# A change to a kernel

A Trainium2 kernel in raw Bass. Each change is traced through the code before it is run; then its result is given, and at the end why.

## The inputs

From the reference program:

~~~python
kernel_name = 'mk_adj_resnorm_d4_adj_64_e7ca5b'
~~~

The reference program's inputs, by name, type and shape:

~~~text
x: float32 [8192, 64]
adj: float32 [8192, 8192]
L0_gnn_t: float32 [1]
L0_gnn_B: float32 [64, 64]
L0_gnn_W1: float32 [65, 256]
L0_gnn_b1: float32 [256]
L0_gnn_W2: float32 [256, 64]
L0_gnn_b2: float32 [64]
L1_gnn_weights: float32 [4, 64, 64]
L1_gnn_bias: float32 [64]
L2_gnn_W: float32 [128, 64]
L2_gnn_b: float32 [64]
L3_gnn_weight: float32 [64, 64]
L3_gnn_bias: float32 [64]
~~~

## The kernel

This version passes the check below. Parts that the changes do not touch are left out, as marked.

~~~python
import math
from collections import namedtuple
import concourse.bass as bass
from concourse import mybir
from concourse.alu_op_type import AluOpType as ALU
Pair = namedtuple("Pair", "c k r kind I J pr opens closes first_of_block")
def block_of(k, r, NB):
    return NB - 1 - r if k % 2 else r
def sweep_groups(k, NB):
    blocks = [block_of(k, r, NB) for r in range(NB)]
    out = []
    if k == 1:
        for r in range(NB):
            single, older = ("S", r, blocks[r:]), ("P", r, blocks[:r])
            out += [single] if r == 0 else [single, older] if r < 3 else [older, single]
        return out
    if k < 5:
        order = "D2 D1 D0 D3 D4 P1 D5 P2 D6 P3 D7 P4 P5 P6 P7"
    else:
        order = "D2 D1 D0 D3 D4 P1 D5 P2 P3 D6 P4 D7 P5 P6 P7"
    for name in order.split():
        r = int(name[1:])
        out.append((name[0], r, [blocks[r]] if name[0] == "D" else blocks[:r]))
    return out
def graph_layers(nc, at, x_rows, x_cols, t_col, b_t, w1, w1_t, b1_c, w2, bias_rows, l1_w, l2_w, l3_w,
                 ident, rank_mats, drop, out):
    f32, f32r, bf16 = mybir.dt.float32, mybir.dt.float32r, mybir.dt.bfloat16
    ACT = mybir.ActivationFunctionType
    AX = mybir.AxisListType.X
    P = 128
    D = x_cols.shape[0]
    N = x_cols.shape[1]
    BLK = 1024
    NB = N // BLK
    G = N // P
    Q = BLK // P
    NP = 4
    NR = 6
    NH = 3
    NW = 4
    HALF = 512
    HID = w1.shape[1]
    HC = HID // P
    EPS = 1e-5
    L2_EPS = 1e-12
    CUT = 100
    MARK = 256
    LN2 = math.log(2.0)
    SCALE = float(2 ** (127 - CUT))
    at_off = [nc.sbuf_base]
    def place(name, shape, dt, at_byte=None):
        size = 2 if dt == bf16 else 4
        for n in shape[1:]:
            size *= n
        off = (at_off[0] + 31) // 32 * 32 if at_byte is None else at_byte
        if at_byte is None:
            at_off[0] = off + size
        return nc.alloc_sbuf_tensor_at(name, shape, dt, offset=off), off
    T, T_at = place("T", [P, G, 2, 2, D], f32r)
    SV, SV_at = place("SV", [P, N], f32)
    O, _ = place("O", [P, G, D], f32)
# ... lines 62 to 65 left out
    TT, _ = place("TT", [D, BLK], f32, UT_at)
    OT, _ = place("OT", [P, BLK], f32, UT_at)
    ST1, GS_at = place("ST1", [P, Q, 2, D], f32r)
    ST = [place("ST0", [P, Q, 2, D], f32r, UT_at)[0], ST1]
    TX, _ = place("TX", [D + 1, BLK], f32, GS_at)
    hT, hT_at = place("hT", [P, HC, BLK], f32)
    xr, _ = place("xr", [P, Q, D], f32, hT_at)
    sq, _ = place("sq", [P, Q, D], f32, hT_at + 4 * Q * D)
    xo, _ = place("xo", [P, Q, D], f32, hT_at + 8 * Q * D)
    l1w_sb, _ = place("l1w_sb", [P, 4, D], f32, hT_at)
# ... lines 76 to 83 left out
    pick1, _ = place("pick1", [P, D + 1], f32)
# ... lines 85 to 88 left out
    l2w_sb, _ = place("l2w_sb", [D + 1, 2 * D], f32)
    l2wb, _ = place("l2wb", [P, D], f32)
    l3w_sb, _ = place("l3w_sb", [D, D], f32)
    both, _ = place("both", [P, D], f32)
    rank_b, _ = place("rank_b", [P, 2, P], bf16)
    bias, _ = place("bias", [P, 4, D], f32)
    RS, _ = place("RS", [P, G], f32)
    RD, _ = place("RD", [P, G], f32)
    st1, _ = place("st1", [P, Q], f32)
    st2, _ = place("st2", [P, Q], f32)
    st3, _ = place("st3", [P, Q], f32)
    w_bias, _ = place("w_bias", [P, 1], f32)
    spare, _ = place("spare", [P, 1], f32)
    S, _ = place("S", [P, G, 2 * D], f32r, SV_at)
    block_bytes = Q * 4 * D * 4
    M, _ = place("M", [P, Q, BLK], bf16, T_at + 6 * block_bytes)
    Wf, _ = place("Wf", [P, NW, BLK], f32r, T_at + 4 * block_bytes)
    assert at_off[0] <= nc.sbuf_usable_end, (at_off, nc.sbuf_usable_end)
    sem = nc.alloc_semaphore
    raw_in = [sem(f"raw_in{s}") for s in range(NR)]
    hi_done, lo_done = sem("hi_done"), sem("lo_done")
    hi_used, pair_done = sem("hi_used"), sem("pair_done")
    sv_act, sv_dve = sem("sv_act"), sem("sv_dve")
    ut_act, ut_dve = sem("ut_act"), sem("ut_dve")
    comb_done, psf_free = sem("comb_done"), sem("psf_free")
    h_done, tanh_done = sem("h_done"), sem("tanh_done")
    x_done, tp_done, tt_done, w_done = sem("x_done"), sem("tp_done"), sem("tt_done"), sem("w_done")
    xo_done, tpx_done, tx_done = sem("xo_done"), sem("tpx_done"), sem("tx_done")
    var_ready, sd_ready = sem("var_ready"), sem("sd_ready")
    v_done, t_init, res_done = sem("v_done"), sem("t_init"), sem("res_done")
    shi_done, s_done = sem("shi_done"), sem("s_done")
    st_done = sem("st_done")
    mix_done, mix_used = sem("mix_done"), sem("mix_used")
    dve_chain, pool_chain = sem("dve_chain"), sem("pool_chain")
    c_x, c_bias = [sem(f"c_x{b}") for b in range(NB)], sem("c_bias")
    c_hid, c_rest, c_w, c_xc = sem("c_hid"), sem("c_rest"), sem("c_w"), sem("c_xc")
    pool_ready, const_ready = sem("pool_ready"), sem("const_ready")
    half = [sem(f"half{h}") for h in range(2)]
    rank_done, wt_done, weigh_done = sem("rank_done"), sem("wt_done"), sem("weigh_done")
    ot_done, rows_done, rows_used = sem("ot_done"), sem("rows_done"), sem("rows_used")
    out_ready, out_all = sem("out_ready"), sem("out_all")
    ACC = [nc.alloc_psum_tensor(f"ACC{a}", [P, BLK], f32) for a in range(2)]
    PSF = nc.alloc_psum_tensor("PSF", [P, Q, P], f32)
    PST = nc.alloc_psum_tensor("PST", [P, BLK], f32)[:]
    PSF_flat = PSF[:].rearrange("p q n -> p (q n)")
    def ph(slot):
        return slice(D * slot, D * slot + D)
    def u_slot(k):
        return (k - 1) % 2
    def cols(I):
        return slice(I * BLK, (I + 1) * BLK)
    def gs(I):
        return slice(I * Q, (I + 1) * Q)
    pairs, acc_of, group_end, row_end, group_order = [], {}, {}, {}, []
    turn = 0
    for k in range(1, 6):
        for kind, r, blocks in sweep_groups(k, NB):
            acc_of[k, kind, r] = turn % 2
            turn += 1
            for J in blocks:
                for pr in range(NP):
                    pairs.append(Pair(len(pairs), k, r, kind, block_of(k, r, NB), J, pr,
                                      J == blocks[0] and pr == 0, J == blocks[-1] and pr == NP - 1, pr == 0))
            group_order.append((k, kind, r))
            group_end[k, kind, r] = row_end[k, r] = pairs[-1].c
    n_pairs = len(pairs)
    last_use = {(p.k, p.J): p.c for p in pairs}
    n_all = n_pairs + NB * NB * NP
# ... lines 157 to 164 left out
    def due(engine, c, step, k, r):
        at_c[engine].setdefault(c, []).append((step, k, r))
    due("DVE", 8, "consts", 1, 0)
    due("PE", 12, "mix", 1, 0)
    due("DVE", 16, "mixed", 1, 0)
    due("DVE", group_end[4, "D", 1], "one", 4, 0)
    for b in range(1, NB):
        due("DVE", (b - 1) * NP, "t_init", 0, b)
    for r in range(NB):
        c = row_end[1, r] - 16
        due("PE", c, "hid0", 1, r)
# ... lines 176 to 178 left out
    for k, kind, r in group_order:
# ... lines 180 to 217 left out
        elif r < NB - 1:
# ... lines 219 to 222 left out
                due("DVE", c + 2, "sum", k, r)
            due("PE", c + 2, "comb", k, r)
            due("DVE", c + 5, "fin_a", k, r)
            due("ACT", c + 7, "root", k, r)
            due("DVE", c + 7, "fin_b", k, r)
            due("ACT", c + 10, "root", k, r)
            due("DVE", c + 10, "fin_c", k, r)
            due("PE", c + 11, "tp", k, r)
            due("ACT", c + 14, "tt", k, r)
            due("PE", c + 16, "l3w", k, r)
            due("ACT", c + 20, "s_hi", k, r)
            due("DVE", c + 19, "s_lo", k, r)
        else:
            due("DVE", c - 3, "whole", k, r)
            due("PE", c - 2, "tpx", k, r)
            due("ACT", c, "tx", k, r)
            due("DVE", c + 1, "sum", k, r)
            due("PE", c + 3, "comb", k, r)
            due("DVE", c + 7, "fin_a", k, r)
            due("ACT", c + 5, "root", k, r)
            due("DVE", c + 10, "fin_b", k, r)
            due("ACT", c + 8, "root", k, r)
            due("DVE", c + 13, "fin_c", k, r)
            due("PE", c + 11, "tp", k, r)
            due("ACT", c + 12, "tt", k, r)
            due("PE", c + 13, "l3w", k, r)
            due("ACT", c + 14, "s_hi", k, r)
            due("DVE", c + 18, "s_lo", k, r)
    for I in range(NB - 1):
        c = n_pairs + (I + 1) * NP * NB - 1
        due("ACT", c + 2, "ot", 6, I)
        due("PE", c + 4, "rows", 6, I)
        due("DVE", c + 8, "out_a", 6, I)
        due("DVE", c + 9, "out_b", 6, I)
        due("DVE", c + 10, "out_c", 6, I)
        due("DVE", c + 11, "out_d", 6, I)
    def steps(engine, c):
        return at_c[engine].get(c, ())
    def numbered(engine, *names):
        count = {}
        for c in sorted(at_c[engine]):
            for step, k, r in at_c[engine][c]:
                if step in names:
                    count[step, k, r] = len(count) + 1
        return count
    act_sv = numbered("ACT", "diag", "keep")
    dve_sv = numbered("DVE", "diag", "sum")
    act_st = numbered("ACT", "st")
    d_turn = {(k, r): n for n, (k, kind, r) in enumerate(key for key in group_order if key[1] == "D")}
    d_end = {n: group_end[k, "D", r] for (k, r), n in d_turn.items()}
    act_ut = numbered("ACT", "ut")
    dve_ut = numbered("DVE", "ut")
    combs = numbered("PE", "comb")
    psf_put = numbered("PE", "comb", "w02", "l3w")
    psf_got = numbered("DVE", "fin_a", "res", "s_lo")
    assert [key[1:] for key in psf_put] == [key[1:] for key in psf_got]
    tps, whole_no = numbered("PE", "tp"), numbered("DVE", "whole")
    pst_turn = numbered("PE", "tp", "tpx")
    def sv_kept(k, I):
        return act_sv["keep", k, block_of(k, I, NB)]
    def readers(k, kind, r):
        if k == 1:
            kept = [(sv_act, act_sv["keep", k, r])] if kind == "P" else []
            if r and group_end[k, kind, r] == row_end[k, r]:
                return kept + [(ut_dve, dve_ut["ut", k, r])]
            return kept + [(ut_act, act_ut["ut", k, r])]
        if kind == "D":
            return [(sv_act, act_sv["diag", k, r])] + ([(sv_dve, dve_sv["diag", k, r])] if r < NB - 1 else [])
        return [(sv_dve, dve_sv["sum", k, r])] + ([(sv_act, act_sv["keep", k, r])] if k < 5 else [])
# ... lines 292 to 296 left out
    out_acc = (PST, PSF_flat)
    with nc.Block() as block:
        @block.sync
        def _(sp):
            for c in range(n_all):
                if c < NB * NP and c % NP == 0:
                    g = gs(pairs[c].J)
                    sp.dma_start(O[:, g], x_rows[:, g]).then_inc(c_x[c // NP], 16)
                    if c == 0:
                        sp.dma_start(bias[:], bias_rows).then_inc(c_bias, 16)
                if c < n_pairs:
                    I, J, pr = pairs[c].I, pairs[c].J, pairs[c].pr
                else:
                    I, o = divmod(c - n_pairs, NB * NP)
                    J, pr = divmod(NB * NP - 1 - o, NP)
                s, before = c % NR, c - NR
                if 0 <= before < n_pairs:
                    sp.wait_ge(pair_done, before + 1)
                elif before >= n_pairs:
                    sp.wait_ge(half[0], 2 * (before - n_pairs) + 2)
                    sp.wait_ge(half[1], 2 * (before - n_pairs) + 2)
                sp.dma_start(raw[:, s], at[(I * NB + J) * NP + pr].rearrange(
                    "p (s i) -> p s i", s=2)).then_inc(raw_in[s], 16)
        @block.gpsimd
        def _(pool):
            for n, src in enumerate((w1_t, b1_c, t_col)):
                pool.dma_start(hb_sb[:, n, :], src).then_inc(c_hid, 16)
            for lo_p in (0, D):
                pool.dma_start(l1w_sb[lo_p:lo_p + D], l1_w).then_inc(c_rest, 16)
                pool.dma_start(l2wb[lo_p:lo_p + D], l2_w[:, D:2 * D]).then_inc(c_rest, 16)
            pool.dma_start(rank_f[:], rank_mats).then_inc(c_rest, 16)
            pool.dma_start(eye[:], ident).then_inc(c_rest, 16)
            pool.dma_start(bt_sb[:], b_t).then_inc(c_rest, 16)
            pool.dma_start(drop_sb[:], drop).then_inc(c_rest, 16)
            for dst, src in ((w1_sb[:], w1), (w2_sb[:], w2), (l2w_sb[0:D], l2_w), (l3w_sb[:], l3_w),
                             (l2w_sb[D:D + 1, 0:D], bias_rows[0:1, 2, :])):
                pool.dma_start(dst, src).then_inc(c_w, 16)
            pool.dma_start(SV[0:D, :], x_cols).then_inc(c_xc, 16)
            nc.gpsimd.memset(pick1[:], 0.0).then_inc(pool_chain, 1)
            pool.wait_ge(pool_chain, 1)
            nc.gpsimd.memset(l2w_sb[D:D + 1, D:2 * D], 0.0).then_inc(pool_chain, 1)
            pool.wait_ge(pool_chain, 2)
            for b in range(NB):
                g = gs(block_of(1, b, NB))
                nc.gpsimd.memset(T[:, g, 0, 1].bitcast(f32), 1.0)
                nc.gpsimd.memset(T[:, g, 1, 1].bitcast(f32), 0.0).then_inc(pool_ready, 1)
        @block.scalar
        def _(act):
            roots = [0]
            def split_hi(c):
                act.wait_ge(raw_in[c % NR], 16 * (c // NR + 1))
                if c >= NH:
                    act.wait_ge(hi_used, c - NH + 1)
                    act.wait_ge(lo_done, c - NH + 1)
                nc.scalar.copy(hi[:, c % NH], raw[:, c % NR]).then_inc(hi_done, 1)
            def weights(m):
                act.wait_ge(rank_done, m + 1)
                if m >= NW:
                    act.wait_ge(weigh_done, m - NW + 1)
                nc.scalar.activation(Wf[:, m % NW, :], rank_banks[m % 2], ACT.Exp, scale=-LN2,
                                     bias=w_bias[:, 0:1]).then_inc(wt_done, 1)
            def root():
                roots[0] += 1
                act.wait_ge(var_ready, roots[0])
                nc.scalar.activation(st2[:], st1[:], ACT.Sqrt).then_inc(sd_ready, 1)
            def evacuate_out(I):
                act.wait_ge(weigh_done, (I + 1) * G)
                nc.scalar.copy(OT[:], out_acc[I % 2]).then_inc(ot_done, 1)
            def step(what, k, r):
                I, u, v = block_of(k, r, NB), ph(u_slot(k)), ph(1 - u_slot(k))
                if what == "diag":
                    part = v if r < NB - 1 else slice(0, P)
                    act.wait_ge(pair_done, group_end[k, "D", r] + 1)
                    nc.scalar.copy(SV[part, cols(I)], ACC[acc_of[k, "D", r]][part, :]).then_inc(sv_act, 1)
                elif what == "st":
                    act.wait_ge(v_done, v_count[k - 1, I])
                    if k == 3:
                        act.wait_ge(pair_done, d_end[d_turn[k, r] - 2] + 1)
                        src, dst = T[:, gs(I), :, u_slot(k)], ST[d_turn[k, r] % 2][:]
                    else:
                        act.wait_ge(pair_done, last_use[k - 1, I] + 1)
                        src, dst = T[:, gs(I), 1, u_slot(k)], T[:, gs(I), 0, 1 - u_slot(k)]
                    nc.scalar.copy(dst, src.bitcast(f32)).then_inc(st_done, 1)
                elif what == "ut":
                    kind = "S" if r < 3 else "P"
                    act.wait_ge(pair_done, group_end[k, kind, r] + 1)
                    if r:
                        act.wait_ge(w_done, r)
                    nc.scalar.copy(UT[:], ACC[acc_of[k, kind, r]][:]).then_inc(ut_act, 1)
                elif what == "keep":
                    if k == 1:
                        act.wait_ge(pair_done, group_end[k, "P", r] + 1)
                    else:
                        act.wait_ge(comb_done, combs["comb", k, r])
                    nc.scalar.copy(SV[v, cols(I)], ACC[acc_of[k, "P", r]][v, :]).then_inc(sv_act, 1)
                elif what in ("tanh0", "tanh1"):
                    c = int(what[-1])
                    if c == 0:
                        act.wait_ge(mix_done, 1)
                        if r:
                            act.wait_ge(res_done, r)
                    act.wait_ge(h_done, 2 * r + c + 1)
                    nc.scalar.activation(hT[:, c, :], PST, ACT.Tanh, bias=hb_sb[:, 0, c:c + 1]).then_inc(
                        tanh_done, 1)
                elif what == "root":
                    root()
                elif what == "tt":
                    act.wait_ge(tp_done, tps["tp", k, r])
                    src = PSF_flat if (k, r) == (5, NB - 1) else PST
                    nc.scalar.copy(TT[:], src[0:D, :]).then_inc(tt_done, 1)
                elif what == "tx":
                    act.wait_ge(tpx_done, r + 1)
                    nc.scalar.copy(TX[0:D, :], PST[0:D, :]).then_inc(tx_done, 1)
                elif what == "s_hi":
                    act.wait_ge(w_done, NB + r + 1)
                    nc.scalar.activation(S[:, gs(I), 0:D], PSF[:, :, 0:D], ACT.Copy, scale=SCALE).then_inc(
                        shi_done, 1)
                elif what == "ot":
                    evacuate_out(r)
            for c in range(n_all):
                if c < n_pairs:
                    split_hi(c)
                else:
# ... lines 420 to 422 left out
                    step(*args)
            evacuate_out(NB - 1)
            nc.scalar.activation(spare[:], w_bias[:], ACT.Sqrt, scale=0.0)
            act.wait_ge(var_ready, roots[0] + 1)
            nc.scalar.activation(RD[:], RS[:], ACT.Sqrt).then_inc(sd_ready, 1)
            for I in range(NB):
                act.wait_ge(out_ready, I + 1)
                act.dma_start(out[I], O[:, gs(I), :]).then_inc(out_all, 16)
            act.wait_ge(out_all, 16 * NB)
        @block.vector
        def _(dve):
            links, roots = [0], [0]
            tt, ts = nc.vector.tensor_tensor, nc.vector.tensor_scalar
            stt, copy = nc.vector.scalar_tensor_tensor, nc.vector.tensor_copy
            a0, a1 = ph(0), ph(1)
            def link(ins):
                links[0] += 1
                ins.then_inc(dve_chain, 1)
                dve.wait_ge(dve_chain, links[0])
            def over_feats(col):
                return col.unsqueeze(2).broadcast_to([P, Q, D])
            def over_rows(row):
                return row.unsqueeze(1).broadcast_to([P, Q, D])
            def first_operand(b):
                g = gs(block_of(1, b, NB))
                dve.wait_ge(c_x[b], 16)
                link(copy(T[:, g, 0, 0], O[:, g]))
                tt(T[:, g, 1, 0], O[:, g], T[:, g, 0, 0].bitcast(f32), ALU.subtract).then_inc(t_init, 1)
                dve.wait_ge(c_bias, 16)
                dve.wait_ge(t_init, b + 1)
                link(tt(O[:, g], O[:, g], over_rows(bias[:, 0, :]), ALU.add))
            def consts():
                dve.wait_ge(c_hid, 48)
                dve.wait_ge(c_rest, 16 * 8)
                dve.wait_ge(pool_ready, 1)
                link(tt(hb_sb[:, 0, :], hb_sb[:, 0, :], hb_sb[:, 2, :], ALU.mult))
                tt(hb_sb[:, 0, :], hb_sb[:, 0, :], hb_sb[:, 1, :], ALU.add)
                copy(rank_b[:], rank_f[:])
                copy(pick1[a0, 0:D], bt_sb[:])
# ... lines 462 to 470 left out
                nc.vector.memset(w_bias[:], -LN2 * (127 - CUT + MARK))
                ts(comb4[:], l1w_sb[:, 3, :], 2.0, None, ALU.mult).then_inc(const_ready, 1)
            def split_lo(c):
                p = pairs[c]
                dve.wait_ge(hi_done, c + 1)
                tt(lo[:, c % NR], raw[:, c % NR], hi[:, c % NH].bitcast(f32), ALU.subtract).then_inc(lo_done, 1)
            def count(m):
# ... lines 478 to 482 left out
                for h in range(2):
# ... lines 484 to 487 left out
                    else:
                        dve.wait_ge(half[h], m)
                        ins = stt(M[:, (m + 1) % Q, part], src, 0.0, M[:, m % Q, part], ALU.not_equal, ALU.add)
                    ins.then_inc(half[h], 1)
            def row_sums():
                link(nc.vector.tensor_reduce(st1[:], xr[:], AX, ALU.add))
            def centre():
                row_sums()
                link(stt(xr[:], over_feats(st1[:]), -1.0 / D, xr[:], ALU.mult, ALU.add))
                link(tt(sq[:], xr[:], xr[:], ALU.mult))
                link(nc.vector.tensor_reduce(st1[:], sq[:], AX, ALU.add))
                ts(st1[:], st1[:], 1.0 / D, EPS, ALU.mult, ALU.add).then_inc(var_ready, 1)
            def rooted():
                roots[0] += 1
                dve.wait_ge(sd_ready, roots[0])
            def scale():
                rooted()
                link(nc.vector.reciprocal(st3[:], st2[:]))
                return tt(xr[:], xr[:], over_feats(st3[:]), ALU.mult)
            def write_v(k, I, src):
                dst = T[:, gs(I), :, 1 - u_slot(k)]
                if k == 1:
                    dst, src = dst[:, :, :, 0:D - 1], src[:, :, 0:D - 1]
                link(copy(dst[:, :, 0], src))
                return tt(dst[:, :, 1], src, dst[:, :, 0].bitcast(f32), ALU.subtract)
            def fin_a(k, r, I):
                g, f0, f1 = gs(I), PSF[:, :, 0:D], PSF[:, :, D:2 * D]
                dve.wait_ge(comb_done, combs["comb", k, r])
                if k == 1:
                    link(copy(RS[:, g], PSF[:, :, D]))
                    link(tt(sq[:], PST[:, 0:Q * D].rearrange("p (q d) -> p q d", q=Q), over_feats(RS[:, g]),
                            ALU.mult))
                    tt(xr[:], f0, sq[:], ALU.subtract).then_inc(psf_free, 1)
                    dve.wait_ge(psf_free, psf_put["comb", k, r])
                    link(tt(xr[:], xr[:], O[:, g, :], ALU.add))
                    centre()
                elif k == 2:
                    write_v(k, I, f0).then_inc(v_done, 1)
                    tt(O[:, g, :], O[:, g, :], f1, ALU.add).then_inc(psf_free, 1)
                elif k == 3:
                    link(tt(xr[:], f0, xo[:], ALU.subtract))
                    write_v(k, I, xr[:]).then_inc(v_done, 1)
                    tt(O[:, g, :], O[:, g, :], f1, ALU.add).then_inc(psf_free, 1)
                elif k == 4:
                    tt(xr[:], f0, O[:, g, :], ALU.add).then_inc(psf_free, 1)
                    dve.wait_ge(psf_free, psf_put["comb", k, r])
                    centre()
                else:
                    link(tt(sq[:], f1, over_feats(RD[:, g]), ALU.mult))
                    if r:
                        dve.wait_ge(tp_done, tps["tp", k, r - 1])
                    tt(xr[:], f0, sq[:], ALU.add).then_inc(psf_free, 1)
                    dve.wait_ge(psf_free, psf_put["comb", k, r])
                    link(stt(sq[:], xr[:], 0.0, xr[:], ALU.max, ALU.mult))
                    nc.vector.tensor_reduce(st1[:], sq[:], AX, ALU.add).then_inc(var_ready, 1)
            def fin_b(k, I):
                if k == 5:
                    rooted()
                    link(ts(st3[:], st2[:], L2_EPS, None, ALU.max))
                    link(nc.vector.reciprocal(st3[:], st3[:]))
                    link(stt(xr[:], xr[:], 0.0, over_feats(st3[:]), ALU.max, ALU.mult))
                    link(tt(xr[:], xr[:], xo[:], ALU.add))
                    centre()
                else:
                    ins = scale()
                    if k == 1:
                        ins.then_inc(x_done, 1)
                        dve.wait_ge(x_done, block_of(1, I, NB) + 1)
                    else:
                        link(ins)
                    write_v(k, I, xr[:]).then_inc(v_done, 1)
            def step(what, k, r):
                I, u = block_of(k, r, NB), ph(u_slot(k))
                g = gs(I)
# ... lines 562 to 565 left out
                elif what == "mixed":
                    dve.wait_ge(mix_done, 1)
                    copy(comb2[:], PSF[:, 0, :]).then_inc(mix_used, 1)
                elif what == "one":
                    dve.wait_ge(pair_done, group_end[3, "D", NB - 1] + 1)
                    nc.vector.memset(TX[D:D + 1, :], 1.0)
                elif what == "ut":
                    kind = "P" if r < 3 else "S"
                    dve.wait_ge(ut_act, act_ut["ut", k, r])
                    if kind == "P":
                        dve.wait_ge(sv_act, act_sv["keep", k, r])
                    dve.wait_ge(pair_done, group_end[k, kind, r] + 1)
                    tt(UT[:], UT[:], ACC[acc_of[k, kind, r]][:], ALU.add).then_inc(ut_dve, 1)
                elif what == "diag":
                    dve.wait_ge(pair_done, group_end[k, "D", r] + 1)
                    dve.wait_ge(sv_act, sv_kept(k - 1, I))
                    tt(SV[u, cols(I)], SV[u, cols(I)], ACC[acc_of[k, "D", r]][u, :], ALU.add).then_inc(sv_dve, 1)
                elif what == "sum":
                    part = u if k < 5 else slice(0, P)
                    dve.wait_ge(pair_done, group_end[k, "P", r] + 1)
                    dve.wait_ge(sv_act, act_sv["diag", k, r])
                    if r < NB - 1:
                        dve.wait_ge(sv_dve, dve_sv["diag", k, r])
                    tt(SV[part, cols(I)], SV[part, cols(I)], ACC[acc_of[k, "P", r]][part, :], ALU.add).then_inc(
                        sv_dve, 1)
                elif what == "whole":
                    dve.wait_ge(v_done, v_count[1 if k == 3 else 4, I])
                    src = T[:, g, :, 1 if k == 3 else 0].bitcast(f32)
                    ins = tt(xo[:], src[:, :, 0], src[:, :, 1], ALU.add)
                    if k == 5:
                        ins.then_inc(xo_done, 1)
                    else:
                        link(ins)
                        link(copy(xo[:, :, D - 1], RS[:, g]))
                elif what == "fin_a":
                    fin_a(k, r, I)
                elif what == "fin_b":
                    fin_b(k, I)
                elif what == "fin_c":
                    link(scale())
                    copy(O[:, g, :], xr[:]).then_inc(x_done, 1)
                elif what == "res":
                    link(ts(RD[:, g], RS[:, g], 1.0, 1.0, ALU.add, ALU.max))
                    nc.vector.reciprocal(RD[:, g], RD[:, g])
                    copy(RS[:, g], xr[:, :, D - 1])
                    dve.wait_ge(w_done, r + 1)
                    tt(O[:, g, :], xr[:], PSF[:, :, 0:D], ALU.add).then_inc(psf_free, 1)
                    dve.wait_ge(psf_free, psf_put["w02", k, r])
                    tt(O[:, g, :], O[:, g, :], over_rows(bias[:, 1, :]), ALU.add).then_inc(res_done, 1)
                elif what == "s_lo":
                    dve.wait_ge(shi_done, r + 1)
                    stt(S[:, g, D:2 * D], PSF[:, :, 0:D], SCALE, S[:, g, 0:D].bitcast(f32), ALU.mult,
                        ALU.subtract).then_inc(s_done, 1)
                    dve.wait_ge(s_done, r + 1)
                    dve.sem_inc(psf_free, 1)
                elif what == "out_a":
                    out_a(r)
                elif what == "out_b":
                    out_b(r)
                elif what == "out_c":
                    out_c(r)
                elif what == "out_d":
                    out_d(r)
            def out_a(I):
                dve.wait_ge(rows_done, I + 1)
                tt(xr[:], out_acc[I % 2][:, 0:Q * D].rearrange("p (q d) -> p q d", q=Q), O[:, gs(I), :],
                   ALU.add).then_inc(rows_used, 1)
                dve.wait_ge(rows_used, I + 1)
                link(tt(xr[:], xr[:], over_rows(bias[:, 3, :]), ALU.add))
            def out_b(I):
                row_sums()
                link(stt(O[:, gs(I), :], over_feats(st1[:]), -1.0 / D, xr[:], ALU.mult, ALU.add))
            def out_c(I):
                link(tt(sq[:], O[:, gs(I), :], O[:, gs(I), :], ALU.mult))
            def out_d(I):
                link(nc.vector.tensor_reduce(RS[:, gs(I)], sq[:], AX, ALU.add))
            first_operand(0)
            for c in range(n_all):
                if c < n_pairs:
                    split_lo(c)
# ... lines 646 to 648 left out
                for args in steps("DVE", c):
                    step(*args)
            out_a(NB - 1)
            out_b(NB - 1)
            out_c(NB - 1)
            out_d(NB - 1)
            ts(RS[:], RS[:], 1.0 / D, EPS, ALU.mult, ALU.add).then_inc(var_ready, 1)
            rooted()
            link(nc.vector.reciprocal(RD[:], RD[:]))
            for I in range(NB):
                tt(O[:, gs(I), :], O[:, gs(I), :], over_feats(RD[:, gs(I)]), ALU.mult).then_inc(out_ready, 1)
        @block.tensor
        def _(pe):
            mm = nc.tensor.matmul
            def open_acc(key):
                before = held_before[key]
                if before is not None:
                    for counter, n in readers(*before):
                        pe.wait_ge(counter, n)
            def operand_there(p):
                if p.k == 1:
                    if p.r == 0:
                        pe.wait_ge(t_init, p.c // NP + 1)
                        pe.wait_ge(pool_ready, p.c // NP + 1)
                    elif p.kind == "P":
                        pe.wait_ge(v_done, v_count[1, p.J])
                elif p.kind == "D" or p.k == 5:
                    pe.wait_ge(st_done, act_st["st", p.k, block_of(p.k, p.J, NB)])
                else:
                    pe.wait_ge(v_done, v_count[p.k, p.J])
            def multiply(p):
                k, key = p.k, (p.k, p.kind, p.r)
# ... lines 681 to 706 left out
            def transpose(dst, src):
                for q in range(Q):
                    last = mm(dst[0:D, q * P:(q + 1) * P], src[:, q, :], eye[:], start=True, stop=True)
                return last
            def pst_free(what, r):
                for (name, k, row), n in pst_turn.items():
                    if n == pst_turn[what, 5, r] - 1:
                        if name == "tp":
                            pe.wait_ge(tt_done, tps[name, k, row])
                        else:
                            pe.wait_ge(tx_done, row + 1)
            def step(what, k, r):
                I = block_of(k, r, NB)
# ... lines 720 to 804 left out
            def weigh(m):
                I, o = divmod(m, G)
                g = G - 1 - o
                if I == 0 and o % Q == 0:
                    pe.wait_ge(s_done, o // Q + 1)
                if o == 0 and I >= 2:
                    pe.wait_ge(rows_used, I - 1)
                pe.wait_ge(wt_done, m + 1)
                for h in range(2):
                    part = slice(h * HALF, (h + 1) * HALF)
                    ins = mm(out_acc[I % 2][:, part], S[:, g, :], Wf[:, m % NW, part], start=o == 0, stop=o == G - 1)
                ins.then_inc(weigh_done, 1)
            def rows_out(I):
                pe.wait_ge(ot_done, I + 1)
                for q in range(Q):
                    last = mm(out_acc[I % 2][:, q * D:(q + 1) * D], OT[:, q * P:(q + 1) * P], both[:],
                              start=True, stop=True)
                last.then_inc(rows_done, 1)
            for p in pairs:
                multiply(p)
                for args in steps("PE", p.c):
# ... lines 826 to 836 left out
                    for args in steps("PE", n_pairs + m // 2):
# ... lines 838 to 841 left out
_INS = ["at", "x_rows", "x_cols", "t_col", "b_t", "w1", "w1_t", "b1_c", "w2", "bias_rows", "l1_w", "l2_w",
        "l3_w", "ident", "rank_mats", "drop"]
def lay_out(x, adj, L0_gnn_t, L0_gnn_B, L0_gnn_W1, L0_gnn_b1, L0_gnn_W2, L0_gnn_b2, L1_gnn_weights,
            L1_gnn_bias, L2_gnn_W, L2_gnn_b, L3_gnn_weight, L3_gnn_bias):
    import numpy as np
    P, BLK = 128, 1024
    c = np.ascontiguousarray
    x, adj = np.asarray(x), np.asarray(adj)
    N, D = x.shape
    NB, Q = N // BLK, BLK // P
    w1 = np.asarray(L0_gnn_W1)
    HID = w1.shape[1]
# ... lines 854 to 857 left out
    return {
# ... lines 859 to 875 left out
        "drop": c(np.tile(drop, (1, 2))),
    }
def build(nc, arrays, N, D):
    args = [nc.dram_tensor(f"in_{n}", arrays[n].shape, mybir.dt.float32, kind="ExternalInput").ap() for n in _INS]
    out = nc.dram_tensor("out_0", (N // 1024, 128, 8, D), mybir.dt.float32, kind="ExternalOutput").ap()
    graph_layers(nc, *args, out)
def kernel(**inputs):
    import numpy as np
    import concourse.bacc as bacc
    from concourse.bass_utils import run_bass_kernel_spmd
    arrays = lay_out(**inputs)
    N, D = inputs["x"].shape
    nc = bacc.Bacc("TRN2", target_bir_lowering=False, num_devices=1)
    build(nc, arrays, N, D)
    r = run_bass_kernel_spmd(nc, [{f"in_{n}": a for n, a in arrays.items()}], core_ids=[0])
    return np.ascontiguousarray(np.asarray(r.results[0]["out_0"]).transpose(0, 2, 1, 3)).reshape(N, D)
~~~

## The check

Each version is built for the chip and then run in the instruction-level simulator with its race detector on. The run must end, and the outputs must be finite and agree with the reference within bounds. A version can fail by a data race, a semaphore race, a deadlock, NaN or inf, wrong values, a read of memory that it has not written, or a refusal by the build. The simulator fills memory that was never written with NaN and refuses most reads of bytes that still belong to an earlier tile.

## Change 1, to the kernel above

~~~diff
--- before.py
+++ after.py
@@ -118,6 +118,7 @@
     v_done, t_init, res_done = sem("v_done"), sem("t_init"), sem("res_done")
     shi_done, s_done = sem("shi_done"), sem("s_done")
     st_done = sem("st_done")
+    relu_done, sq_done, cen_done, keep_done = sem("relu_done"), sem("sq_done"), sem("cen_done"), sem("keep_done")
     mix_done, mix_used = sem("mix_done"), sem("mix_used")
     dve_chain, pool_chain = sem("dve_chain"), sem("pool_chain")
     c_x, c_bias = [sem(f"c_x{b}") for b in range(NB)], sem("c_bias")
@@ -169,7 +170,7 @@
     due("DVE", 16, "mixed", 1, 0)
     due("DVE", group_end[4, "D", 1], "one", 4, 0)
     for b in range(1, NB):
-        due("DVE", (b - 1) * NP, "t_init", 0, b)
+        due("DVE", b * NP - 2, "t_init", 0, b)
     for r in range(NB):
         c = row_end[1, r] - 16
         due("PE", c, "hid0", 1, r)
@@ -223,15 +224,21 @@
                 due("DVE", c + 2, "sum", k, r)
             due("PE", c + 2, "comb", k, r)
             due("DVE", c + 5, "fin_a", k, r)
-            due("ACT", c + 7, "root", k, r)
-            due("DVE", c + 7, "fin_b", k, r)
-            due("ACT", c + 10, "root", k, r)
-            due("DVE", c + 10, "fin_c", k, r)
-            due("PE", c + 11, "tp", k, r)
-            due("ACT", c + 14, "tt", k, r)
-            due("PE", c + 16, "l3w", k, r)
-            due("ACT", c + 20, "s_hi", k, r)
-            due("DVE", c + 19, "s_lo", k, r)
+            due("ACT", c + 8, "relu", k, r)
+            due("DVE", c + 7, "length", k, r)
+            due("ACT", c + 9, "root", k, r)
+            due("DVE", c + 9, "fin_b1", k, r)
+            due("DVE", c + 10, "fin_b2", k, r)
+            due("ACT", c + 13, "square", k, r)
+            due("DVE", c + 12, "fin_b3", k, r)
+            due("ACT", c + 14, "root", k, r)
+            due("DVE", c + 14, "fin_c", k, r)
+            due("PE", c + 14, "tp", k, r)
+            due("ACT", c + 17, "keep_x", k, r)
+            due("ACT", c + 18, "tt", k, r)
+            due("PE", c + 18, "l3w", k, r)
+            due("ACT", c + 22, "s_hi", k, r)
+            due("DVE", c + 21, "s_lo", k, r)
         else:
             due("DVE", c - 3, "whole", k, r)
             due("PE", c - 2, "tpx", k, r)
@@ -239,23 +246,35 @@
             due("DVE", c + 1, "sum", k, r)
             due("PE", c + 3, "comb", k, r)
             due("DVE", c + 7, "fin_a", k, r)
-            due("ACT", c + 5, "root", k, r)
-            due("DVE", c + 10, "fin_b", k, r)
-            due("ACT", c + 8, "root", k, r)
-            due("DVE", c + 13, "fin_c", k, r)
-            due("PE", c + 11, "tp", k, r)
-            due("ACT", c + 12, "tt", k, r)
-            due("PE", c + 13, "l3w", k, r)
-            due("ACT", c + 14, "s_hi", k, r)
-            due("DVE", c + 18, "s_lo", k, r)
+            due("ACT", c + 5, "relu", k, r)
+            due("DVE", c + 9, "length", k, r)
+            due("ACT", c + 7, "root", k, r)
+            due("DVE", c + 11, "fin_b1", k, r)
+            due("DVE", c + 12, "fin_b2", k, r)
+            due("ACT", c + 10, "square", k, r)
+            due("DVE", c + 14, "fin_b3", k, r)
+            due("ACT", c + 12, "root", k, r)
+            due("DVE", c + 16, "fin_c", k, r)
+            due("PE", c + 14, "tp", k, r)
+            due("ACT", c + 15, "keep_x", k, r)
+            due("ACT", c + 15, "tt", k, r)
+            due("PE", c + 16, "l3w", k, r)
+            due("ACT", c + 17, "s_hi", k, r)
+            due("DVE", c + 21, "s_lo", k, r)
     for I in range(NB - 1):
         c = n_pairs + (I + 1) * NP * NB - 1
+        due("DVE", c - 2, "out_z", 6, I)
         due("ACT", c + 2, "ot", 6, I)
         due("PE", c + 4, "rows", 6, I)
         due("DVE", c + 8, "out_a", 6, I)
-        due("DVE", c + 9, "out_b", 6, I)
-        due("DVE", c + 10, "out_c", 6, I)
-        due("DVE", c + 11, "out_d", 6, I)
+        due("ACT", c + 6, "out_sq", 6, I)
+        due("DVE", c + 10, "out_d", 6, I)
+    c = n_pairs + (NB - 1) * NP * NB - 1
+    due("DVE", c + 11, "out_var", 6, NB - 1)
+    due("ACT", c + 9, "out_root", 6, NB - 1)
+    for I in range(NB - 1):
+        due("DVE", c + 14 + 2 * I, "out_scale", 6, I)
+    due("DVE", n_all - 2, "out_z", 6, NB - 1)
     def steps(engine, c):
         return at_c[engine].get(c, ())
     def numbered(engine, *names):
@@ -268,6 +287,7 @@
     act_sv = numbered("ACT", "diag", "keep")
     dve_sv = numbered("DVE", "diag", "sum")
     act_st = numbered("ACT", "st")
+    squares = numbered("ACT", "relu", "square", "out_sq")
     d_turn = {(k, r): n for n, (k, kind, r) in enumerate(key for key in group_order if key[1] == "D")}
     d_end = {n: group_end[k, "D", r] for (k, r), n in d_turn.items()}
     act_ut = numbered("ACT", "ut")
@@ -302,8 +322,6 @@
                 if c < NB * NP and c % NP == 0:
                     g = gs(pairs[c].J)
                     sp.dma_start(O[:, g], x_rows[:, g]).then_inc(c_x[c // NP], 16)
-                    if c == 0:
-                        sp.dma_start(bias[:], bias_rows).then_inc(c_bias, 16)
                 if c < n_pairs:
                     I, J, pr = pairs[c].I, pairs[c].J, pairs[c].pr
                 else:
@@ -319,6 +337,15 @@
                     "p (s i) -> p s i", s=2)).then_inc(raw_in[s], 16)
         @block.gpsimd
         def _(pool):
+            nc.gpsimd.memset(pick1[:], 0.0).then_inc(pool_chain, 1)
+            pool.wait_ge(pool_chain, 1)
+            nc.gpsimd.memset(l2w_sb[D:D + 1, D:2 * D], 0.0).then_inc(pool_chain, 1)
+            pool.wait_ge(pool_chain, 2)
+            def constant_column(b):
+                g = gs(block_of(1, b, NB))
+                nc.gpsimd.memset(T[:, g, 0, 1].bitcast(f32), 1.0)
+                nc.gpsimd.memset(T[:, g, 1, 1].bitcast(f32), 0.0).then_inc(pool_ready, 1)
+            constant_column(0)
             for n, src in enumerate((w1_t, b1_c, t_col)):
                 pool.dma_start(hb_sb[:, n, :], src).then_inc(c_hid, 16)
             for lo_p in (0, D):
@@ -331,18 +358,17 @@
             for dst, src in ((w1_sb[:], w1), (w2_sb[:], w2), (l2w_sb[0:D], l2_w), (l3w_sb[:], l3_w),
                              (l2w_sb[D:D + 1, 0:D], bias_rows[0:1, 2, :])):
                 pool.dma_start(dst, src).then_inc(c_w, 16)
+            for b in range(1, NB):
+                constant_column(b)
+            pool.wait_ge(pair_done, NP)
             pool.dma_start(SV[0:D, :], x_cols).then_inc(c_xc, 16)
-            nc.gpsimd.memset(pick1[:], 0.0).then_inc(pool_chain, 1)
-            pool.wait_ge(pool_chain, 1)
-            nc.gpsimd.memset(l2w_sb[D:D + 1, D:2 * D], 0.0).then_inc(pool_chain, 1)
-            pool.wait_ge(pool_chain, 2)
-            for b in range(NB):
-                g = gs(block_of(1, b, NB))
-                nc.gpsimd.memset(T[:, g, 0, 1].bitcast(f32), 1.0)
-                nc.gpsimd.memset(T[:, g, 1, 1].bitcast(f32), 0.0).then_inc(pool_ready, 1)
+            for I in range(NB - 1):
+                pool.wait_ge(out_ready, I + 1)
+                pool.dma_start(out[I], O[:, gs(I), :]).then_inc(out_all, 16)
         @block.scalar
         def _(act):
             roots = [0]
+            act.dma_start(bias[:], bias_rows).then_inc(c_bias, 16)
             def split_hi(c):
                 act.wait_ge(raw_in[c % NR], 16 * (c // NR + 1))
                 if c >= NH:
@@ -359,6 +385,10 @@
                 roots[0] += 1
                 act.wait_ge(var_ready, roots[0])
                 nc.scalar.activation(st2[:], st1[:], ACT.Sqrt).then_inc(sd_ready, 1)
+            def out_root(part):
+                roots[0] += 1
+                act.wait_ge(var_ready, roots[0])
+                nc.scalar.activation(RD[:, part], RS[:, part], ACT.Sqrt).then_inc(sd_ready, 1)
             def evacuate_out(I):
                 act.wait_ge(weigh_done, (I + 1) * G)
                 nc.scalar.copy(OT[:], out_acc[I % 2]).then_inc(ot_done, 1)
@@ -411,8 +441,24 @@
                     act.wait_ge(w_done, NB + r + 1)
                     nc.scalar.activation(S[:, gs(I), 0:D], PSF[:, :, 0:D], ACT.Copy, scale=SCALE).then_inc(
                         shi_done, 1)
+                elif what == "relu":
+                    act.wait_ge(psf_free, psf_put["comb", k, r])
+                    nc.scalar.activation(xr[:], xr[:], ACT.Relu).then_inc(relu_done, 1)
+                    act.wait_ge(relu_done, r + 1)
+                    nc.scalar.activation(sq[:], xr[:], ACT.Square).then_inc(sq_done, 1)
+                elif what == "square":
+                    act.wait_ge(cen_done, r + 1)
+                    nc.scalar.activation(sq[:], xr[:], ACT.Square).then_inc(sq_done, 1)
+                elif what == "keep_x":
+                    act.wait_ge(x_done, tps["tp", k, r])
+                    nc.scalar.copy(O[:, gs(I), :], xr[:]).then_inc(keep_done, 1)
                 elif what == "ot":
                     evacuate_out(r)
+                elif what == "out_sq":
+                    act.wait_ge(rows_used, r + 1)
+                    nc.scalar.activation(sq[:], O[:, gs(r), :], ACT.Square).then_inc(sq_done, 1)
+                elif what == "out_root":
+                    out_root(slice(0, r * Q))
             for c in range(n_all):
                 if c < n_pairs:
                     split_hi(c)
@@ -423,11 +469,9 @@
                     step(*args)
             evacuate_out(NB - 1)
             nc.scalar.activation(spare[:], w_bias[:], ACT.Sqrt, scale=0.0)
-            act.wait_ge(var_ready, roots[0] + 1)
-            nc.scalar.activation(RD[:], RS[:], ACT.Sqrt).then_inc(sd_ready, 1)
-            for I in range(NB):
-                act.wait_ge(out_ready, I + 1)
-                act.dma_start(out[I], O[:, gs(I), :]).then_inc(out_all, 16)
+            out_root(slice((NB - 1) * Q, G))
+            act.wait_ge(out_ready, NB)
+            act.dma_start(out[NB - 1], O[:, gs(NB - 1), :]).then_inc(out_all, 16)
             act.wait_ge(out_all, 16 * NB)
         @block.vector
         def _(dve):
@@ -455,6 +499,15 @@
                 dve.wait_ge(c_hid, 48)
                 dve.wait_ge(c_rest, 16 * 8)
                 dve.wait_ge(pool_ready, 1)
+                dve.wait_ge(c_w, 80)
+                nc.vector.tensor_reduce(st1[:, 0:4], l1w_sb[:], AX, ALU.add)
+                nc.vector.tensor_reduce(st3[:, 0:2], bias[:, 1:4:2, :], AX, ALU.add)
+                link(nc.vector.tensor_reduce(st3[0:D, 2:3], l3w_sb[:], AX, ALU.add))
+                stt(bias[:, 1:4:2, :], st3[:, 0:2].unsqueeze(2).broadcast_to([P, 2, D]), -1.0 / D,
+                    bias[:, 1:4:2, :], ALU.mult, ALU.add)
+                stt(l3w_sb[:], st3[0:D, 2:3].broadcast_to([D, D]), -1.0 / D, l3w_sb[:], ALU.mult, ALU.add)
+                link(stt(l1w_sb[:], st1[:, 0:4].unsqueeze(2).broadcast_to([P, 4, D]), -1.0 / D, l1w_sb[:],
+                         ALU.mult, ALU.add))
                 link(tt(hb_sb[:, 0, :], hb_sb[:, 0, :], hb_sb[:, 2, :], ALU.mult))
                 tt(hb_sb[:, 0, :], hb_sb[:, 0, :], hb_sb[:, 1, :], ALU.add)
                 copy(rank_b[:], rank_f[:])
@@ -491,10 +544,13 @@
                     ins.then_inc(half[h], 1)
             def row_sums():
                 link(nc.vector.tensor_reduce(st1[:], xr[:], AX, ALU.add))
-            def centre():
+            def less_means():
                 row_sums()
-                link(stt(xr[:], over_feats(st1[:]), -1.0 / D, xr[:], ALU.mult, ALU.add))
+                return stt(xr[:], over_feats(st1[:]), -1.0 / D, xr[:], ALU.mult, ALU.add)
+            def variance():
                 link(tt(sq[:], xr[:], xr[:], ALU.mult))
+                mean_squares()
+            def mean_squares():
                 link(nc.vector.tensor_reduce(st1[:], sq[:], AX, ALU.add))
                 ts(st1[:], st1[:], 1.0 / D, EPS, ALU.mult, ALU.add).then_inc(var_ready, 1)
             def rooted():
@@ -520,7 +576,8 @@
                     tt(xr[:], f0, sq[:], ALU.subtract).then_inc(psf_free, 1)
                     dve.wait_ge(psf_free, psf_put["comb", k, r])
                     link(tt(xr[:], xr[:], O[:, g, :], ALU.add))
-                    centre()
+                    link(less_means())
+                    variance()
                 elif k == 2:
                     write_v(k, I, f0).then_inc(v_done, 1)
                     tt(O[:, g, :], O[:, g, :], f1, ALU.add).then_inc(psf_free, 1)
@@ -531,31 +588,21 @@
                 elif k == 4:
                     tt(xr[:], f0, O[:, g, :], ALU.add).then_inc(psf_free, 1)
                     dve.wait_ge(psf_free, psf_put["comb", k, r])
-                    centre()
+                    variance()
                 else:
                     link(tt(sq[:], f1, over_feats(RD[:, g]), ALU.mult))
                     if r:
                         dve.wait_ge(tp_done, tps["tp", k, r - 1])
+                        dve.wait_ge(keep_done, r)
                     tt(xr[:], f0, sq[:], ALU.add).then_inc(psf_free, 1)
-                    dve.wait_ge(psf_free, psf_put["comb", k, r])
-                    link(stt(sq[:], xr[:], 0.0, xr[:], ALU.max, ALU.mult))
-                    nc.vector.tensor_reduce(st1[:], sq[:], AX, ALU.add).then_inc(var_ready, 1)
             def fin_b(k, I):
-                if k == 5:
-                    rooted()
-                    link(ts(st3[:], st2[:], L2_EPS, None, ALU.max))
-                    link(nc.vector.reciprocal(st3[:], st3[:]))
-                    link(stt(xr[:], xr[:], 0.0, over_feats(st3[:]), ALU.max, ALU.mult))
-                    link(tt(xr[:], xr[:], xo[:], ALU.add))
-                    centre()
+                ins = scale()
+                if k == 1:
+                    ins.then_inc(x_done, 1)
+                    dve.wait_ge(x_done, block_of(1, I, NB) + 1)
                 else:
-                    ins = scale()
-                    if k == 1:
-                        ins.then_inc(x_done, 1)
-                        dve.wait_ge(x_done, block_of(1, I, NB) + 1)
-                    else:
-                        link(ins)
-                    write_v(k, I, xr[:]).then_inc(v_done, 1)
+                    link(ins)
+                write_v(k, I, xr[:]).then_inc(v_done, 1)
             def step(what, k, r):
                 I, u = block_of(k, r, NB), ph(u_slot(k))
                 g = gs(I)
@@ -601,9 +648,22 @@
                     fin_a(k, r, I)
                 elif what == "fin_b":
                     fin_b(k, I)
+                elif what == "length":
+                    dve.wait_ge(sq_done, squares["relu", k, r])
+                    nc.vector.tensor_reduce(st1[:], sq[:], AX, ALU.add).then_inc(var_ready, 1)
+                elif what == "fin_b1":
+                    rooted()
+                    link(ts(st3[:], st2[:], L2_EPS, None, ALU.max))
+                    link(nc.vector.reciprocal(st3[:], st3[:]))
+                    link(tt(xr[:], xr[:], over_feats(st3[:]), ALU.mult))
+                    link(tt(xr[:], xr[:], xo[:], ALU.add))
+                elif what == "fin_b2":
+                    less_means().then_inc(cen_done, 1)
+                elif what == "fin_b3":
+                    dve.wait_ge(sq_done, squares["square", k, r])
+                    mean_squares()
                 elif what == "fin_c":
-                    link(scale())
-                    copy(O[:, g, :], xr[:]).then_inc(x_done, 1)
+                    scale().then_inc(x_done, 1)
                 elif what == "res":
                     link(ts(RD[:, g], RS[:, g], 1.0, 1.0, ALU.add, ALU.max))
                     nc.vector.reciprocal(RD[:, g], RD[:, g])
@@ -618,27 +678,35 @@
                         ALU.subtract).then_inc(s_done, 1)
                     dve.wait_ge(s_done, r + 1)
                     dve.sem_inc(psf_free, 1)
+                elif what == "out_z":
+                    out_z(r)
                 elif what == "out_a":
                     out_a(r)
-                elif what == "out_b":
-                    out_b(r)
-                elif what == "out_c":
-                    out_c(r)
                 elif what == "out_d":
+                    dve.wait_ge(sq_done, squares["out_sq", k, r])
                     out_d(r)
+                elif what == "out_var":
+                    out_var(slice(0, r * Q))
+                elif what == "out_scale":
+                    if r == 0:
+                        done = slice(0, (NB - 1) * Q)
+                        rooted()
+                        link(nc.vector.reciprocal(RD[:, done], RD[:, done]))
+                    out_scale(r)
+            def out_z(I):
+                if I == 0:
+                    dve.wait_ge(keep_done, NB)
+                link(tt(O[:, gs(I), :], O[:, gs(I), :], over_rows(bias[:, 3, :]), ALU.add))
             def out_a(I):
                 dve.wait_ge(rows_done, I + 1)
-                tt(xr[:], out_acc[I % 2][:, 0:Q * D].rearrange("p (q d) -> p q d", q=Q), O[:, gs(I), :],
+                tt(O[:, gs(I), :], out_acc[I % 2][:, 0:Q * D].rearrange("p (q d) -> p q d", q=Q), O[:, gs(I), :],
                    ALU.add).then_inc(rows_used, 1)
-                dve.wait_ge(rows_used, I + 1)
-                link(tt(xr[:], xr[:], over_rows(bias[:, 3, :]), ALU.add))
-            def out_b(I):
-                row_sums()
-                link(stt(O[:, gs(I), :], over_feats(st1[:]), -1.0 / D, xr[:], ALU.mult, ALU.add))
-            def out_c(I):
-                link(tt(sq[:], O[:, gs(I), :], O[:, gs(I), :], ALU.mult))
             def out_d(I):
                 link(nc.vector.tensor_reduce(RS[:, gs(I)], sq[:], AX, ALU.add))
+            def out_var(part):
+                ts(RS[:, part], RS[:, part], 1.0 / D, EPS, ALU.mult, ALU.add).then_inc(var_ready, 1)
+            def out_scale(I):
+                tt(O[:, gs(I), :], O[:, gs(I), :], over_feats(RD[:, gs(I)]), ALU.mult).then_inc(out_ready, 1)
             first_operand(0)
             for c in range(n_all):
                 if c < n_pairs:
@@ -649,14 +717,13 @@
                 for args in steps("DVE", c):
                     step(*args)
             out_a(NB - 1)
-            out_b(NB - 1)
-            out_c(NB - 1)
+            dve.wait_ge(rows_used, NB)
+            link(tt(sq[:], O[:, gs(NB - 1), :], O[:, gs(NB - 1), :], ALU.mult))
             out_d(NB - 1)
-            ts(RS[:], RS[:], 1.0 / D, EPS, ALU.mult, ALU.add).then_inc(var_ready, 1)
+            out_var(gs(NB - 1))
             rooted()
-            link(nc.vector.reciprocal(RD[:], RD[:]))
-            for I in range(NB):
-                tt(O[:, gs(I), :], O[:, gs(I), :], over_feats(RD[:, gs(I)]), ALU.mult).then_inc(out_ready, 1)
+            link(nc.vector.reciprocal(RD[:, gs(NB - 1)], RD[:, gs(NB - 1)]))
+            out_scale(NB - 1)
         @block.tensor
         def _(pe):
             mm = nc.tensor.matmul
~~~

### Trace

1. The hunks, in order.
 - New semaphores `relu_done`, `sq_done`, `cen_done`, `keep_done`.
 - `t_init` slots move to 2, 6, ..., 26.
 - Layer k=5 gets new slots and new steps: relu, length, fin_b1/2/3, square, keep_x.
 - Output slots are re-planned: out_z, out_sq, out_var, out_root, out_scale. `squares` numbers ACT's increments of `sq_done`.
 - The `bias` DMA moves from SP to ACT.
 - Pool's memsets up to `constant_column(0)` go first, the `SV` DMA waits for `pair_done`, and seven output DMAs move to Pool.
 - ACT gains Relu and Square on `xr`/`sq`, a copy to `O`, and `out_root`.
 - DVE centres `l1w_sb`, `l3w_sb` and bias rows 1 and 3, drops the centring at k=4 and in the output, and splits fin_b.
 - The output tail is split in two.

2. Startup. Does `t_init` at slot `b*NP - 2` stall PE? For b=1 DVE reaches slot 2, where ACT's `split_hi(2)` needs only its load. For b=7 the slot is 26, where ACT needs `hi_used >= 24`, pairs of blocks 0 to 5. SP issues block 7's `O` load at c=28, after `pair_done >= 22` at c=27; pair 21 is block 5. No cycle.

3. Does `consts` read `bias` before its load? `first_operand(0)` ran `dve.wait_ge(c_bias, 16)` on the same queue. The weights have `c_rest` 128 and the new `c_w` 80, all five loads. `pick1`'s memset precedes `pool_ready` 1 through `pool_chain` waits. Closed.

4. Shapes in `consts`: `l1w_sb` [128,4,64] reduces to `st1[:, 0:4]`, bias rows 1 and 3 to `st3[:, 0:2]`, `l3w_sb` [64,64] to `st3[0:D, 2:3]`. Only the third reduce is linked. The Trainium skill says VectorE's queue is strict FIFO, so the third completion follows the other two. The centred `l1w_sb` is linked before `comb4` reads it, and `const_ready` comes after all. PE's wait on it is in omitted lines.

5. Pool. `pool.wait_ge(pair_done, NP)` needs the four pairs of block 0, hence `pool_ready` 1 and `t_init` 1. Both come earlier, and columns 1 to 7 are filled before that wait. The k=1 "keep" writes `ph(1)`, partitions 64 to 127, away from the DMA's 0 to 63. The reader of `c_xc` is omitted.

6. Is the mean really zero at k=4? `O` is the scaled `xr` from the centred k=1, plus products with centred `l1w_sb`, plus centred bias row 1. k=1 still calls `less_means`. For the output, `O` holds the normalised `xr`, bias row 3 is centred, and the product uses centred `l3w_sb`. Subtracting means from weight rows over output features commutes with mixing on the left. The values agree on the printed lines.

7. k=5 hand-offs, row r. `fin_a` increments `psf_free`; ACT waits for exactly `psf_put["comb", k, r]`, applies Relu, waits `relu_done` r+1, then Square increments `sq_done`. "length" waits for it before reducing. `fin_b1` waits for the root, then changes `xr`. `less_means` increments `cen_done`; ACT's square waits; `fin_b3` waits `sq_done`. Scaling by 1/length after Relu equals the old expression, which also took the max with 0 before it multiplied.

8. Does the removed DVE wait on `psf_free` leave `sem_inc` in `s_lo` racing with the `tt`'s increment? Rows 0 to 3 are 12 slots apart by group sizes. `fin_a(r+1)` is at c+17, `length(r+1)` at c+19, `s_lo(r)` at c+21. `length` waits for `sq_done`, which ACT gives after seeing that `psf_free`. With 20 or more slots between rows, `s_lo(r)` comes first. Ordered both ways.

9. `xr` reuse. Row r+1 waits both `tp_done` and `keep_done >= r+1` before overwriting. `keep_x` waits `x_done` at `tps["tp", k, r]`, the index its matching "tt" uses for `tp_done`. With k=1 contributing eight `x_done`, k=5 gives 9 to 16. That PE has eight k=1 "tp" steps fits `s_hi` waiting `w_done` NB+r+1; the due lines are omitted.

10. Could slots deadlock? ACT at slot a needs `lo_done` through a-3. Relu 8 against length 7 needs lo 5; square 13 against fin_b3 12 needs 10; s_hi 22 against s_lo 21 needs 19. All are reached. PE's tp at c+14 waits for fin_c at c+14, which needs no later PE pair. For row 7, each ACT or PE wait on DVE is at most two slots ahead (relu 5/fin_a 7, square 10/fin_b2 12, tp 14/fin_c 16), the spacing the old root and tp had.

11. PSF order: comb(r+1)=g+2 against l3w(r)=18, fin_a(r+1)=g+5 against s_lo(r)=21. Both compare g with 16, so the assert's orders agree for g = 12, 20, 24. For row 7, g=28 also agrees.

12. `xo`: `fin_b1` moves from c+7 to c+9, and the next row's "whole" overwrites `xo` at an omitted slot. At the printed row-7 offset of c-3 it would land on c+9 and be appended after `fin_b1`. The exact slot is unseen; no fault is shown.

13. Output. `out_z(0)` at n_pairs+29 waits `keep_done` 8, whose last copy is at n_pairs+14, and covers the other blocks. `out_a(I)` takes one PSUM input. `out_sq(I)` waits `rows_used` I+1, incremented after the linked `out_d(I-1)` read `sq`. `out_d` waits its `squares` number.

14. The last slots: c = n_pairs+223, out_var +11, out_root +9, out_scale +14 to +26, so at most n_pairs+249, below n_pairs+256. `out_var` follows `out_d(6)` at +10. `RS` and `RD` split at 56 columns, so the tail's 56 to 64 is disjoint. The last block gets `out_z` at n_pairs+254 before the tail's `out_a(7)`.

15. `out_ready` reaches 7 in the loop and 8 in the tail. Pool issues blocks 0 to 6, ACT block 7. `out_all` 128 needs all eight DMAs in full, so no partial count satisfies it.

16. Weighing: no race, cycle or unwritten read follows from the printed lines. The riskiest access is the ACT copy of `xr` to `O` against DVE's next overwrite, closed by `dve.wait_ge(keep_done, r)`. The residual doubt is the hidden "whole" slot. The forecast is a pass.

Verdict before the run: it passes the check (chance of passing: 80 in 100).

### Result

The version failed with a semaphore race.

~~~text
SemaphoreRace: Activation (I-7951) increments semaphore 165:out_all from 112 to 128 and is not ordered after Pool (I-30968)'s wait for it >= 112, which can be met by Pool (I-2567) (incremented it to 16), Pool (I-2569) (incremented it to 32), Pool (I-2571) (incremented it to 48), Pool (I-2573) (incremented it to 64), Pool (I-2575) (incremented it to 80), Pool (I-2577) (incremented it to 96), Pool (I-2579) (incremented it to 112) and also by Pool (I-2569) (incremented it to 32), Pool (I-2571) (incremented it to 48), Pool (I-2573) (incremented it to 64), Pool (I-2575) (incremented it to 80), Pool (I-2577) (incremented it to 96), Pool (I-2579) (incremented it to 112) and this update: on hardware the wait may pass after either.
~~~

## Trying a fix

The message sets Activation's update of `out_all`, 112 to 128, against a Pool wait for 112. The update is that of `act.dma_start(out[NB - 1], ...)`. The seven Pool updates, 16 to 112, are those of the new Pool output loop. No printed Pool line waits on `out_all`; the wait is likely one that the build adds at the end of Pool's stream for its own DMAs, 7 * 16 = 112. The block 7 DMA waits only for `out_ready` 8, so it follows neither that wait nor Pool's landings, and its 16 can replace one of Pool's. Step 15 weighed only ACT's wait for 128. The change split one counter over two queues. Each of the two queues needs its own. `c_bias` moved whole to ACT.

~~~diff
--- before.py
+++ after.py
@@ -120,4 +120,5 @@
     st_done = sem("st_done")
     relu_done, sq_done, cen_done, keep_done = sem("relu_done"), sem("sq_done"), sem("cen_done"), sem("keep_done")
+    out_last = sem("out_last")
     mix_done, mix_used = sem("mix_done"), sem("mix_used")
     dve_chain, pool_chain = sem("dve_chain"), sem("pool_chain")
@@ -472,6 +473,7 @@
             out_root(slice((NB - 1) * Q, G))
             act.wait_ge(out_ready, NB)
-            act.dma_start(out[NB - 1], O[:, gs(NB - 1), :]).then_inc(out_all, 16)
-            act.wait_ge(out_all, 16 * NB)
+            act.dma_start(out[NB - 1], O[:, gs(NB - 1), :]).then_inc(out_last, 16)
+            act.wait_ge(out_last, 16)
+            act.wait_ge(out_all, 16 * (NB - 1))
         @block.vector
         def _(dve):
~~~

`out_all` now receives only Pool's seven increments, so a wait for 112 needs all of them. `out_last` receives only ACT's 16, and ACT still waits for all eight stores. No data access moves. One semaphore is added; the message numbers `out_all` 165, well under 256. The remaining risk is a wrong value or a late race that the first message hid, chiefly in the centred weights, whose readers are partly left out. A pass is likely. Chance of passing: 90 in 100.

The patched version passed the check.

The run confirms that the two edits together remove the semaphore race; the message reports the Pool wait, but no printed line issues it, so that the build adds it stays inferred. The patched version was not run on a chip. The patch cures the fault, adds no ordering between the queues and gives up no part of the change. No other printed place needs the same repair.

## Why change 1 failed

The deciding rule is the message's: a wait must not be satisfiable by different sets of increments, unless the uncounted one is ordered after the wait or after the increments it counted. The Trainium skill's DMA page gives the mechanism: two DMAs in flight on one semaphore can fill each other's count. Before the change ACT issued all eight stores and waited for every increment.

On a chip Pool's wait could pass early, but no printed Pool line follows it, and in the failing version ACT's final wait still needs every block landed. On the printed lines only the checker objects; not run on a chip.

The trace in hindsight. Step 15 went wrong: "`out_all` 128 needs all eight DMAs in full, so no partial count satisfies it." That holds for ACT's wait, the only one examined. The step left out a wait on Pool's queue for the semaphore that its own DMAs increment.

The printed code showed the hazard's shape: the diff splits one semaphore between `pool.dma_start(out[I], ...)` and `act.dma_start(out[NB - 1], ...)`. A wait at Pool's own total is then ambiguous, unless ACT's store is ordered after that wait or after Pool's seven increments. The old kernel kept issuer and wait on one queue, and the step did not ask what that had protected. Step 5 treated Pool's queue but stopped at the `SV` load.

Step 16's "no race" fell with step 15. The DVE and ACT hand-offs in steps 7 to 9 are the same in the patched version.

To carry over. When a change moves some DMAs of a group to Pool's queue, check that each issuing queue has its own completion semaphore, and test every total at which a queue might wait for its own DMAs, not only the final sum.
